# A change to a kernel

A Trainium2 kernel in Tile for eight cores. Each change is traced through the code before it is run; then its result is given, and at the end why.

## The inputs

From the reference program:

~~~python
kernel_name = 'mk_adj_resnorm_d4_adj_r2_ca4e2f'
~~~

The reference program's inputs, by name, type and shape, before any split over the cores:

~~~text
x: bfloat16 [1354, 256]
adj: bfloat16 [1354, 1354]
L0_gnn_weight: bfloat16 [256, 256]
L1_gnn_W_sa: bfloat16 [256, 256]
L1_gnn_a_sa: bfloat16 [1, 512]
L1_gnn_W_gcnb: bfloat16 [256, 256]
L1_gnn_b_gcnb: bfloat16 [256]
L1_gnn_Wa: bfloat16 [1, 512]
L1_gnn_ba: bfloat16 [1]
L1_gnn_Wb: bfloat16 [1, 512]
L1_gnn_bb: bfloat16 [1]
L2_gnn_W: bfloat16 [256, 256]
L2_gnn_b: bfloat16 [256]
L3_gnn_W_stack: bfloat16 [2, 256, 512]
~~~

## The kernel

This version passes the check below.

~~~python
import numpy as np
import concourse.bass as bass
from concourse import mybir
from concourse.masks import make_identity
A = mybir.AluOpType
F = mybir.ActivationFunctionType
BF = mybir.dt.bfloat16
F32 = mybir.dt.float32
X = mybir.AxisListType.X
ET = mybir.EngineType
NK = 11
PB = 42
KB = 112
L = 128 + PB
TAIL = 1242
BIG = 1e30
EPS = 1e-5
COL = [128 * k for k in range(8)] + [1024, 1136, TAIL]
KP = [128] * 8 + [KB] * 3
TILES = ((0, 128), (1, PB))
BANKS = ((0, 3), (3, 6), (6, 8), (8, 11))
def input_shard_spec():
    return {}
def kernel(tc, ins, outs):
    nc = tc.nc
    V, S, G, PE, SP = nc.vector, nc.scalar, nc.gpsimd, nc.tensor, nc.sync
    x, adj, out = ins["x"], ins["adj"], outs[0]
    pid = SP.partition_id()
    vtab = np.ones((8, PB, 1), np.float32)
    for c in range(8):
        for r in range(14):
            if 14 * c + r < 6:
                vtab[c, 28 + r, 0] = 0.0
    vt_dram = nc.inline_tensor(vtab, name="own_valid")
    from contextlib import ExitStack
    with ExitStack() as es:
        cst = es.enter_context(tc.sbuf_pool(name="cst", bufs=1))
        wk = es.enter_context(tc.sbuf_pool(name="wk", bufs=2))
        psd = es.enter_context(tc.psum_pool(name="psd", bufs=1))
        pss = es.enter_context(tc.psum_pool(name="pss", bufs=7))
        def ct(shape, dt, name):
            return cst.tile(shape, dt, name=name)
        def ps(bf=False):
            if bf:
                return pss.tile([128, 1024], BF, name="ps")
            return pss.tile([128, 512], F32, name="ps")
        XA, XB, XTA, XTB = {}, {}, {}, {}
        for n in (1, 2):
            XA[n] = ct([128, 2, 8, 128], BF, f"xga{n}")
        for n in (3, 4, 5):
            XA[n] = ct([128, 8, 256], BF, f"xga{n}")
        for n in (1, 2, 3, 4, 5):
            XB[n] = ct([KB, 3, 256], BF, f"xgb{n}")
        for n in (3, 4):
            XTA[n] = ct([128, 2, 8, 128], BF, f"xtga{n}")
            XTB[n] = ct([128, 2, 3, KB], BF, f"xtgb{n}")
        srgA = ct([128, 8, 2], F32, "srgA")
        srgB = ct([KB, 3, 2], F32, "srgB")
        cdA = ct([128, 8], F32, "cdA")
        cdB = ct([PB, 8], F32, "cdB")
        shared = [t[:] for d in (XA, XB, XTA, XTB) for t in d.values()] + [srgA[:], srgB[:], cdA[:], cdB[:]]
        cc = es.enter_context(tc.collective(replica_groups=[list(range(8))], shared_outs=shared, sems=26))
        es.enter_context(tc.manual_schedule(engines={ET.PE, ET.Activation, ET.DVE, ET.Pool, ET.SP}))
        sems = iter(cc.sems)
        def bcast(dst, src, pat, rearrange=False):
            s = next(sems)
            kw = {"rearrange": pat} if rearrange else {"repeat": pat}
            inc = cc.remote_dma_broadcast_einops(dst, src, remote_sem=s, sizes={"r": 14} if "r)" in pat else None, **kw)
            cc.wait_inc(s, inc, acquire=[dst])
        w0 = ct([128, 2, 256], BF, "w0")
        xa = ct([128, NK, 256], BF, "xa")
        ar = ct([128, 1354], BF, "ar")
        br = ct([PB, 1354], BF, "br")
        x0 = ct([128, 2, 256], BF, "x0")
        adjv = adj[1024:1248, :].rearrange("(k c r) n -> c k r n", c=8, r=14)
        adjt = adj[TAIL:1354, :].rearrange("(c r) n -> c r n", r=14)
        xv = x[1024:1248, :].rearrange("(k c r) n -> c k r n", c=8, r=14)
        xt = x[TAIL:1354, :].rearrange("(c r) n -> c r n", r=14)
        wsa = ct([128, 2, 256], BF, "wsa")
        abc = ct([128, 512], BF, "abc")
        S.preload_act_table_set("exp_and_others")
        S.dma_start(out=w0[:], in_=ins["L0_gnn_weight"].rearrange("(h p) f -> p h f", p=128))
        S.dma_start(out=xa[:, 0:4, :], in_=x[0:512, :].rearrange("(k p) f -> p k f", p=128))
        SP.dma_start(out=ar[:, 0:768], in_=adj[bass.ds(pid * 128, 128), 0:768])
        SP.dma_start(out=br[0:28, :], in_=adjv[bass.ds(pid, 1), :, :, :])
        SP.dma_start(out=br[28:42, :], in_=adjt[bass.ds(pid, 1), :, :])
        SP.dma_start(out=ar[:, 768:1354], in_=adj[bass.ds(pid * 128, 128), 768:1354])
        SP.dma_start(out=xa[:, 4:8, :], in_=x[512:1024, :].rearrange("(k p) f -> p k f", p=128))
        SP.dma_start(out=xa[0:KB, 8:10, :], in_=x[1024:1248, :].rearrange("(k p) f -> p k f", p=KB))
        SP.dma_start(out=xa[0:KB, 10, :], in_=x[TAIL:1354, :])
        SP.dma_start(out=wsa[:], in_=ins["L1_gnn_W_sa"].rearrange("(h p) f -> p h f", p=128))
        SP.dma_start(out=abc[:], in_=ins["L1_gnn_a_sa"][:, :].broadcast_to([128, 512]))
        SP.dma_start(out=x0[:, 0, :], in_=x[bass.ds(pid * 128, 128), :])
        SP.dma_start(out=x0[0:28, 1, :], in_=xv[bass.ds(pid, 1), :, :, :])
        SP.dma_start(out=x0[28:42, 1, :], in_=xt[bass.ds(pid, 1), :, :])
        ownv = ct([PB, 1], F32, "ownv")
        SP.dma_start(out=ownv[:], in_=vt_dram[bass.ds(pid, 1), :, :])
        zer = ct([128, 512], BF, "zer")
        V.memset(zer[:], 0.0)
        ident = ct([128, 128], BF, "ident")
        make_identity(nc, ident[:])
        adjT = ct([128, NK, L], BF, "adjT")
        V.memset(adjT[96:128, 8:11, :], 0.0)
        onesb = ct([128, 128], BF, "onesb")
        V.memset(onesb[:], 1.0)
        vones = ct([128, 128], BF, "vones")
        V.memset(vones[:], 1.0)
        V.memset(vones[0:6, :], 0.0)
        epsc = ct([128, 1], F32, "epsc")
        V.memset(epsc[:], EPS)
        mhalf = ct([128, 1], F32, "mhalf")
        V.memset(mhalf[:], -0.5)
        srs = ct([128, 2], F32, "srs")
        V.memset(srs[:, 0:1], 1.0)
        V.memset(srs[:, 1:2], -0.01)
        rcd = ct([128, 2], F32, "rcd")
        w3 = ct([128, 2, 2, 512], BF, "w3")
        SP.dma_start(out=w3[:], in_=ins["L3_gnn_W_stack"].rearrange("l (h p) f -> p l h f", p=128))
        wb = ct([128, 2, 258], BF, "wb")
        SP.dma_start(out=wb[:, :, 0:256], in_=ins["L1_gnn_W_gcnb"].rearrange("(h p) f -> p h f", p=128))
        wab = ct([128, 4, 2], BF, "wab")
        SP.dma_start(out=wab[:, :, 0:1], in_=ins["L1_gnn_Wa"].rearrange("o (q p) -> p q o", p=128))
        SP.dma_start(out=wab[:, :, 1:2], in_=ins["L1_gnn_Wb"].rearrange("o (q p) -> p q o", p=128))
        bias1 = ct([128, 258], BF, "bias1")
        G.memset(bias1[:], 0.0)
        SP.dma_start(out=bias1[0:1, 0:256], in_=ins["L1_gnn_b_gcnb"][:].unsqueeze(0))
        SP.dma_start(out=bias1[0:1, 256:257], in_=ins["L1_gnn_ba"][:].unsqueeze(0))
        SP.dma_start(out=bias1[0:1, 257:258], in_=ins["L1_gnn_bb"][:].unsqueeze(0))
        w2 = ct([128, 2, 256], BF, "w2")
        SP.dma_start(out=w2[:], in_=ins["L2_gnn_W"].rearrange("(h p) f -> p h f", p=128))
        b2 = ct([128, 256], BF, "b2")
        SP.dma_start(out=b2[:], in_=ins["L2_gnn_b"][:].unsqueeze(0).broadcast_to([128, 256]))
        c128 = ct([128, 1], F32, "c128")
        V.memset(c128[:], 1.0 / 128)
        arm = ct([128, 1354], BF, "arm")
        brm = ct([PB, 1354], BF, "brm")
        bigm = ct([128, NK, L], BF, "bigm")
        maskT = ct([128, NK, L], BF, "maskT")
        dg = ct([128, 2, 128], BF, "dg")
        V.memset(dg[:, 1, 0:PB], 0.0)
        dummy = psd.tile([128, 512], F32, name="dummy")
        def fill(n, N=512):
            for _ in range(n):
                PE.matmul(dummy[:, 0:N], lhsT=zer[:, 0:128], rhs=zer[:, 0:N], start=True, stop=True, skip_group_check=True)
        fill(7)
        ba = ct([128, NK, 256], BF, "ba")
        V.tensor_scalar(out=ba[:, 0:4, :], in0=xa[:, 0:4, :], scalar1=0.0, scalar2=None, op0=A.is_gt)
        V.tensor_scalar(out=brm[:], in0=br[:], scalar1=0.0, scalar2=None, op0=A.not_equal)
        sw = ct([128, 2, 256], BF, "sw")
        S.activation(sw[:], w0[:], F.Sign)
        bwT = ct([128, 2, 256], BF, "bwT")
        pt = ps(True)
        for h in range(2):
            for q in range(2):
                PE.transpose(pt[:, h * 256 + q * 128:h * 256 + q * 128 + 128], sw[:, q, h * 128:h * 128 + 128], ident[:])
        S.copy(bwT[:].rearrange("p h f -> p (h f)"), pt[:, 0:512])
        for gi, (k0, k1) in enumerate(BANKS):
            pt = ps(True)
            Pk = KP[k0]
            for k in range(k0, k1):
                o = (k - k0) * L
                PE.transpose(pt[0:Pk, o:o + 128], ar[:, COL[k]:COL[k] + Pk], ident[:])
            for k in range(k0, k1):
                o = (k - k0) * L
                PE.transpose(pt[0:Pk, o + 128:o + L], br[:, COL[k]:COL[k] + Pk], ident[0:PB, 0:PB])
            dst = adjT[0:Pk, k0:k1, :].rearrange("p k i -> p (k i)")
            n = (k1 - k0) * L
            if gi % 2 == 0:
                V.tensor_copy(dst, pt[0:Pk, 0:n])
                if gi == 0:
                    V.tensor_scalar(out=ba[:, 4:8, :], in0=xa[:, 4:8, :], scalar1=0.0, scalar2=None, op0=A.is_gt)
                else:
                    V.tensor_scalar(out=ba[0:KB, 8:11, :], in0=xa[0:KB, 8:11, :], scalar1=0.0, scalar2=None, op0=A.is_gt)
            else:
                S.copy(dst, pt[0:Pk, 0:n])
        V.memset(adjT[0:6, 10, :], 0.0)
        def aggmm(pt, h, k, lhs, mat):
            PE.matmul(pt[h][:, 0:L], lhsT=lhs, rhs=mat[0:KP[k], k, :],
                      start=(k == 0), stop=(k == NK - 1), skip_group_check=True)
        def pair():
            return ps(), ps()
        def evac2(pt, name):
            st = wk.tile([128, L], BF, name=name + "0"), wk.tile([128, L], BF, name=name + "1")
            V.tensor_copy(st[0][:], pt[0][:, 0:L])
            S.copy(st[1][:], pt[1][:, 0:L])
            return st
        def dense(st, t, w_of, n, extra=None):
            P = TILES[t][1]
            pt = ps()
            for h in range(2):
                PE.matmul(pt[0:P, 0:n], lhsT=st[h][:, 128 * t:128 * t + P], rhs=w_of(h),
                          start=(h == 0), stop=(h == 1 and extra is None), skip_group_check=True)
            if extra is not None:
                extra(pt, P, t)
            return pt
        def wt(shape, dt, name):
            return wk.tile(shape, dt, name=name)
        def ln_stats(y, t, P):
            st = wt([128, 6], F32, f"bst{t}")
            mv = wt([128, 2], F32, f"bmv{t}")
            V.bn_stats(st[0:P], y)
            return st, mv
        def ln_aggr(st, mv, t, P, pool):
            rs = wt([128, 1], F32, f"brs{t}")
            V.bn_aggr(mv[0:P], st[0:P])
            if pool:
                V.tensor_scalar(out=mv[0:P, 1:2], in0=mv[0:P, 1:2], scalar1=EPS, scalar2=None, op0=A.add)
                G.tensor_tensor(out=rs[0:P], in0=mv[0:P, 1:2], in1=mhalf[0:P], op=A.pow)
            else:
                S.activation(rs[0:P], mv[0:P, 1:2], F.Ln, bias=epsc[0:P])
                S.activation(rs[0:P], rs[0:P], F.Exp, scale=-0.5)
            return rs
        def ln_apply(y, mv, rs, P, dst):
            V.tensor_scalar(out=dst, in0=y, scalar1=mv[0:P, 0:1], scalar2=rs[0:P], op0=A.subtract, op1=A.mult)
        def tv(T, t, h):
            P = TILES[t][1]
            return T[:, 256 * t + h * P:256 * t + (h + 1) * P]
        def pe_T(xs, t, pt=None):
            P = TILES[t][1]
            pt = pt or ps(True)
            for h in range(2):
                PE.transpose(pt[:, h * P:h * P + P], xs[0:P, t, h * 128:h * 128 + 128], ident[0:P, 0:P])
            return pt
        M = ct([128, 2, 2, 256], BF, "M")
        def m_T(l):
            wT = wt([128, 4, 256], BF, "wT")
            for g in range(2):
                pt = ps(True)
                for q in range(2):
                    for h in range(2):
                        PE.transpose(pt[:, q * 256 + h * 128:q * 256 + h * 128 + 128],
                                     w3[:, l, h, (2 * g + q) * 128:(2 * g + q) * 128 + 128], ident[:])
                dst = wT[:, 2 * g:2 * g + 2, :].rearrange("p a b -> p (a b)")
                S.copy(dst, pt[:, 0:512])
            return wT
        def m_mm(l, wT):
            pt = ps()
            for h in range(2):
                for q in range(2):
                    PE.matmul(pt[:, h * 256:h * 256 + 256], lhsT=wT[:, q, h * 128:h * 128 + 128], rhs=wT[:, 2 + q, :],
                              start=(h == 0 and q == 0), stop=(q == 1), skip_group_check=True)
            return pt
        def m_ev(l, pt):
            S.copy(M[:, l].rearrange("p a b -> p (a b)"), pt[:])
        wlr = ct([128, 2, 2], F32, "wlr")
        junk = ct([128, 256], F32, "junk")
        wlb = ct([128, 2, 128], BF, "wlb")
        wrc = ct([128, 2, 1], BF, "wrc")
        p0 = pair()
        for k in range(NK):
            for h in range(2):
                aggmm(p0, h, k, ba[0:KP[k], k, h * 128:h * 128 + 128], adjT)
        def wvec(s, hs=(0, 1)):
            for h in hs:
                V.tensor_tensor_reduce(out=junk[:], in0=wsa[:, h, :], in1=abc[:, s * 256:s * 256 + 256],
                                       op0=A.mult, op1=A.add, scale=1.0, scalar=0.0, accum_out=wlr[:, h, s:s + 1])
        wvec(1)
        V.tensor_copy(wrc[:], wlr[:, :, 1:2])
        t0 = evac2(p0, "aggs")
        ownvb = ct([PB, 1], BF, "ownvb")
        V.tensor_copy(ownvb[:], ownv[:])
        fill(3)
        po = [dense(t0, t, lambda h: bwT[:, h, :], 256) for t in range(2)]
        wT0 = m_T(0)
        fill(1)
        cds = ct([128, NK], F32, "cds")
        x1 = ct([128, 2, 256], BF, "x1")
        x1T = ct([128, 340], BF, "x1T")
        sro = ct([128, 2, 2], F32, "sro")
        srr = ct([128, 2], F32, "srr")
        y = [wt([128, 256], F32, f"y{t}") for t in range(2)]
        def y_l0(t, P):
            V.scalar_tensor_tensor(out=y[t][0:P], in0=po[t][0:P, 0:256], scalar=0.0, in1=x0[0:P, t, :], op0=A.max, op1=A.add)
        psr = {}
        def sr_mm(t, P):
            for h in range(2):
                PE.matmul(psr[t][0:P, 0:1], lhsT=tv(x1T, t, h), rhs=wrc[:, h, :], start=(h == 0), stop=(h == 1), skip_group_check=True)
        def sr_out(t, P):
            V.tensor_scalar(out=sro[0:P, t, :], in0=srs[0:P], scalar1=psr[t][0:P, 0:1], scalar2=None, op0=A.mult)
        def wl_b(h):
            V.tensor_scalar(out=wlb[:, h, :], in0=onesb[:], scalar1=wlr[:, h, 0:1], scalar2=None, op0=A.mult)
        ptA = ps(True)
        psl = ps()
        psr[0] = ps()
        ptB = ps(True)
        psr[1] = ps()
        pT = pair()
        pU = pair()
        pR = ps()
        pBt = [ps(), ps()]
        def x1k(k, h):
            return XA[1][:, h, k, :] if k < 8 else XB[1][:, k - 8, h * 128:h * 128 + 128]
        def T_mm(h, ks):
            for k in ks:
                aggmm(pT, h, k, x1k(k, h), adjT)
        def sl_mm(t, P):
            for h in range(2):
                PE.matmul(psl[:, 128 * t:128 * t + P], lhsT=wlb[:, h, :], rhs=tv(x1T, t, h), start=(h == 0 and t == 0), stop=(h == 1), skip_group_check=True)
        y_l0(0, 128)
        stA, mvA = ln_stats(y[0][:], 0, 128)
        rsA = ln_aggr(stA, mvA, 0, 128, True)
        y_l0(1, PB)
        wvec(0, (0,))
        ln_apply(y[0][:], mvA, rsA, 128, x1[:, 0, :])
        bcast(XA[1][:, 0], x1[:, 0, 0:128], "R p f -> S p R f")
        bcast(XA[1][:, 1], x1[:, 0, 128:256], "R p f -> S p R f")
        pt = pe_T(x1, 0, ptA)
        S.copy(x1T[:, 0:256], pt[:, 0:256])
        stB, mvB = ln_stats(y[1][0:PB], 1, PB)
        rsB = ln_aggr(stB, mvB, 1, PB, True)
        wvec(0, (1,))
        wl_b(0)
        wl_b(1)
        fill(2)
        sr_mm(0, 128)
        sl_mm(0, 128)
        sr_out(0, 128)
        bcast(srgA[:], sro[:, 0, :], "R p f -> S p R f")
        T_mm(0, range(8))
        ln_apply(y[1][0:PB], mvB, rsB, PB, x1[0:PB, 1, :])
        pt = pe_T(x1, 1, ptB)
        S.copy(x1T[:, 256:340], pt[:, 0:84])
        bcast(XB[1][:], x1[0:PB, 1, :], "R (k r) f -> S (R r) k f")
        V.tensor_scalar(out=bigm[:], in0=adjT[:], scalar1=0.0, scalar2=BIG, op0=A.is_equal, op1=A.mult)
        T_mm(1, range(4))
        sl_mm(1, PB)
        sr_mm(1, PB)
        slb = ct([128, L], F32, "slb")
        S.copy(slb[:], psl[:, 0:L])
        eg = ct([128, L], F32, "eg")
        for t, P in TILES:
            PE.matmul(pBt[t][0:P, 0:258], lhsT=onesb[:, 0:P], rhs=bias1[:], start=True, stop=False, skip_group_check=True)
            for h in range(2):
                PE.matmul(pBt[t][0:P, 256:258], lhsT=tv(x1T, t, h), rhs=wab[:, 2 + h, :], start=False, stop=False, skip_group_check=True)
        T_mm(1, range(4, 8))
        for h in range(2):
            T_mm(h, range(8, NK))
        eT = ct([128, NK, L], BF, "eT")
        for k in range(NK):
            K = KP[k]
            u = wk.tile([128, L], F32, name="u", bufs=4)
            sg = srgA[:, k, :] if k < 8 else srgB[:, k - 8, :]
            V.scalar_tensor_tensor(out=u[0:K], in0=slb[0:K], scalar=sg[:, 0:1], in1=bigm[0:K, k, :], op0=A.add, op1=A.max)
            S.activation(eT[0:K, k, :], u[0:K], F.Exp, bias=sg[:, 1:2], scale=-0.99)
            if k == 1:
                sr_out(1, PB)
                bcast(srgB[:], sro[0:PB, 1, :], "R (k r) f -> S (R r) k f")
            if k == 3:
                V.tensor_copy(wb[:, :, 256:258], wab[:, 0:2, :])
            PE.matmul(pR[:, 0:L], lhsT=onesb[0:K, :], rhs=eT[0:K, k, :], start=(k == 0), stop=(k == NK - 1), skip_group_check=True)
            for kk in ([k - 1] if k > 0 else []) + ([k] if k == NK - 1 else []):
                for h in range(2):
                    aggmm(pU, h, kk, x1k(kk, h), eT)
        Ts = wk.tile([128, L], BF, name="aggs0"), wk.tile([128, L], BF, name="aggs1")
        for h in range(2):
            V.tensor_copy(Ts[h][:], pT[h][:, 0:L])
        S.activation(eg[:], slb[:], F.Exp, scale=0.01)
        def pb_mm(t, P):
            for h in range(2):
                PE.matmul(pBt[t][0:P, 0:258], lhsT=Ts[h][:, 128 * t:128 * t + P], rhs=wb[:, h, :], start=False, stop=(h == 1), skip_group_check=True)
        pb_mm(0, 128)
        pb_mm(1, PB)
        V.tensor_scalar(out=maskT[:], in0=adjT[:], scalar1=0.0, scalar2=None, op0=A.not_equal)
        V.tensor_scalar(out=arm[:], in0=ar[:], scalar1=0.0, scalar2=None, op0=A.not_equal)
        Rrow = ct([128, L], F32, "Rrow")
        V.scalar_tensor_tensor(out=Rrow[:], in0=eg[:], scalar=EPS, in1=pR[:, 0:L], op0=A.mult, op1=A.add)
        Us = evac2(pU, "aggs2")
        def row_to_cols(pt, row):
            for t, P in TILES:
                PE.matmul(pt[0:P, t:t + 1], lhsT=row[:, 128 * t:128 * t + P], rhs=c128[:], start=(t == 0), stop=True, skip_group_check=True)
        pRc = ps()
        row_to_cols(pRc, Rrow)
        pAt = [dense(Us, t, lambda h: wsa[:, h, :], 256) for t in range(2)]
        th, cab, zb, rr = {}, {}, {}, {}
        for t, P in TILES:
            th[t] = wt([128, 2], F32, f"th{t}")
            cab[t] = wt([128, 2], F32, f"cab{t}")
            zb[t] = wt([128, 256], F32, f"zb{t}")
            rr[t] = wt([128, 1], F32, f"rr{t}")
        def gate(t, P):
            S.activation(th[t][0:P], pBt[t][0:P, 256:258], F.Tanh, scale=0.5)
            V.tensor_scalar(out=cab[t][0:P, 1:2], in0=th[t][0:P, 1:2], scalar1=1.0, scalar2=None, op0=A.add)
            S.activation(zb[t][0:P], pBt[t][0:P, 0:256], F.Copy, scale=cab[t][0:P, 1:2])
            V.reciprocal(rr[t][0:P], pRc[0:P, t:t + 1])
            V.scalar_tensor_tensor(out=cab[t][0:P, 0:1], in0=th[t][0:P, 0:1], scalar=1.0, in1=rr[t][0:P], op0=A.add, op1=A.mult)
        gate(0, 128)
        gate(1, PB)
        x2 = ct([128, 2, 256], BF, "x2")
        pM0 = m_mm(0, wT0)
        pDr = ps()
        for k in range(NK):
            PE.matmul(pDr[:, 0:L], lhsT=onesb[0:KP[k], :], rhs=maskT[0:KP[k], k, :], start=(k == 0), stop=(k == NK - 1), skip_group_check=True)
        Drow = ct([128, L], F32, "Drow")
        pD = ps()
        pC = ps()
        fill(2)
        for k in range(NK):
            PE.matmul(pC[0:KP[k], k:k + 1], lhsT=arm[:, COL[k]:COL[k] + KP[k]], rhs=onesb[:, 0:1], start=(k == 0), stop=False, skip_group_check=True)
        for k in range(NK):
            PE.matmul(pC[0:KP[k], k:k + 1], lhsT=brm[:, COL[k]:COL[k] + KP[k]], rhs=ownvb[:], start=False, stop=True, skip_group_check=True)
        y = [wt([128, 256], F32, f"y{t}") for t in range(2)]
        tz = [wt([128, 256], F32, f"tz{t}") for t in range(2)]
        def z_l1(t, P):
            V.scalar_tensor_tensor(out=zb[t][0:P], in0=pAt[t][0:P, 0:256], scalar=cab[t][0:P, 0:1], in1=zb[t][0:P], op0=A.mult, op1=A.add)
            S.activation(tz[t][0:P], zb[t][0:P], F.Tanh, scale=0.25)
        def y_l1(t, P):
            V.scalar_tensor_tensor(out=y[t][0:P], in0=tz[t][0:P], scalar=0.5, in1=x1[0:P, t, :], op0=A.mult, op1=A.add)
        z_l1(0, 128)
        z_l1(1, PB)
        S.copy(Drow[:], pDr[:, 0:L])
        row_to_cols(pD, Drow)
        S.copy(cds[:, 0:8], pC[:, 0:8])
        S.copy(cds[0:KB, 8:11], pC[0:KB, 8:11])
        m_ev(0, pM0)
        S.preload_act_table_set("natural_log_exp_and_others")
        fill(2)
        y_l1(0, 128)
        stA, mvA = ln_stats(y[0][:], 0, 128)
        rsA = ln_aggr(stA, mvA, 0, 128, True)
        y_l1(1, PB)
        ln_apply(y[0][:], mvA, rsA, 128, x2[:, 0, :])
        for h in range(2):
            bcast(XA[2][:, h], x2[:, 0, h * 128:h * 128 + 128], "R p f -> S p R f")
        stB, mvB = ln_stats(y[1][0:PB], 1, PB)
        rsB = ln_aggr(stB, mvB, 1, PB, True)
        bcast(cdA[:], cds[:, 0:8], "R p S -> S p R", rearrange=True)
        bcast(cdB[:], cds[0:KB, 8:11], "R (S r) k -> S (k r) R", rearrange=True)
        ln_apply(y[1][0:PB], mvB, rsB, PB, x2[0:PB, 1, :])
        bcast(XB[2][:], x2[0:PB, 1, :], "R (k r) f -> S (R r) k f")
        def x2k(k, h):
            return XA[2][:, h, k, :] if k < 8 else XB[2][:, k - 8, h * 128:h * 128 + 128]
        V.tensor_reduce(out=rcd[:, 0:1], in_=cdA[:], axis=X, op=A.add)
        V.tensor_reduce(out=rcd[0:PB, 1:2], in_=cdB[:], axis=X, op=A.add)
        V.reciprocal(rcd[:, 0:1], rcd[:, 0:1])
        V.reciprocal(rcd[0:PB, 1:2], rcd[0:PB, 1:2])
        base = ct([128, 2, 256], F32, "base")
        for t, P in TILES:
            dd = wt([128, 1], F32, f"dd{t}")
            V.tensor_tensor(out=dd[0:P], in0=rcd[0:P, t:t + 1], in1=pD[0:P, t:t + 1], op=A.mult)
            V.scalar_tensor_tensor(out=base[0:P, t, :], in0=b2[0:P], scalar=dd[0:P], in1=x2[0:P, t, :], op0=A.mult, op1=A.add)
        pY = pair()
        for h in range(2):
            for k in range(8):
                aggmm(pY, h, k, x2k(k, h), maskT)
        for h in range(2):
            for k in range(8, NK):
                aggmm(pY, h, k, x2k(k, h), maskT)
        Ys = evac2(pY, "aggs")
        po = [dense(Ys, t, lambda h: w2[:, h, :], 256) for t in range(2)]
        fill(1)
        x3 = ct([128, 2, 256], BF, "x3")
        x3T = ct([128, 340], BF, "x3T")
        y = [wt([128, 256], F32, f"y{t}") for t in range(2)]
        def y_l2(t, P):
            V.scalar_tensor_tensor(out=y[t][0:P], in0=po[t][0:P, 0:256], scalar=rcd[0:P, t:t + 1], in1=base[0:P, t, :], op0=A.mult, op1=A.add)
        def emit_T(n, xs, xT, t):
            pt = pe_T(xs, t)
            if t == 0:
                S.copy(xT[:, 0:128], pt[:, 0:128])
                bcast(XTA[n][:, 0], xT[:, 0:128], "R p i -> S p R i")
                S.copy(xT[:, 128:256], pt[:, 128:256])
                bcast(XTA[n][:, 1], xT[:, 128:256], "R p i -> S p R i")
            else:
                S.copy(xT[:, 256:340], pt[:, 0:84])
                bcast(XTB[n][:], xT[:, 256:340].rearrange("p (h i) -> p h i", h=2), "R p h (k r) -> S p h k (R r)")
        def emit_N(n, xs):
            bcast(XA[n][:], xs[:, 0, :], "R p f -> S p R f")
            bcast(XB[n][:], xs[0:PB, 1, :], "R (k r) f -> S (R r) k f")
        qT = {n: [ct([128, L], BF, f"qT{n}{g}") for g in range(2)] for n in (3, 4)}
        def q_A(l, n, xsT):
            pq = pair()
            for g in range(2):
                for h in range(2):
                    PE.matmul(pq[g][:, 0:128], lhsT=M[:, l, h, g * 128:g * 128 + 128], rhs=tv(xsT, 0, h), start=(h == 0), stop=(h == 1), skip_group_check=True)
            return pq
        def q_Aev(n, pq):
            V.tensor_copy(qT[n][0][:, 0:128], pq[0][:, 0:128])
            S.copy(qT[n][1][:, 0:128], pq[1][:, 0:128])
        def q_B(l, n, xsT):
            pq = pair()
            for g in range(2):
                for h in range(2):
                    PE.matmul(pq[g][:, 0:PB], lhsT=M[:, l, h, g * 128:g * 128 + 128], rhs=tv(xsT, 1, h), start=(h == 0), stop=(h == 1), skip_group_check=True)
            V.tensor_copy(qT[n][0][:, 128:L], pq[0][:, 0:PB])
            S.copy(qT[n][1][:, 128:L], pq[1][:, 0:PB])
        y_l2(0, 128)
        fill(5)
        stA, mvA = ln_stats(y[0][:], 0, 128)
        rsA = ln_aggr(stA, mvA, 0, 128, False)
        y_l2(1, PB)
        stB, mvB = ln_stats(y[1][0:PB], 1, PB)
        ln_apply(y[0][:], mvA, rsA, 128, x3[:, 0, :])
        rsB = wt([128, 1], F32, "brs1")
        V.bn_aggr(mvB[0:PB], stB[0:PB])
        S.activation(rsB[0:PB], mvB[0:PB, 1:2], F.Ln, bias=epsc[0:PB])
        pt = pe_T(x3, 0)
        S.copy(x3T[:, 0:128], pt[:, 0:128])
        bcast(XTA[3][:, 0], x3T[:, 0:128], "R p i -> S p R i")
        S.activation(rsB[0:PB], rsB[0:PB], F.Exp, scale=-0.5)
        S.copy(x3T[:, 128:256], pt[:, 128:256])
        bcast(XTA[3][:, 1], x3T[:, 128:256], "R p i -> S p R i")
        pq = q_A(0, 3, x3T)
        ln_apply(y[1][0:PB], mvB, rsB, PB, x3[0:PB, 1, :])
        fill(2)
        q_Aev(3, pq)
        emit_T(3, x3, x3T, 1)
        q_B(0, 3, x3T)
        fill(2)
        emit_N(3, x3)
        def gat(l, n, xs, xsT, during, emit, extra=None):
            sc = [ps() for _ in range(4)]
            def score(k, h):
                b = next(i for i, (k0, k1) in enumerate(BANKS) if k0 <= k < k1)
                o = (k - BANKS[b][0]) * L
                lhs = XTA[n][:, h, k, :] if k < 8 else XTB[n][:, h, k - 8, :]
                PE.matmul(sc[b][0:KP[k], o:o + L], lhsT=lhs, rhs=qT[n][h][:],
                          start=(h == 0 and k == BANKS[b][0]), stop=False, skip_group_check=True)
            for h in range(2):
                for k in range(8):
                    score(k, h)
            for h in range(2):
                for k in range(8, NK):
                    score(k, h)
            c1 = wt([128, 3 * L], BF, "c1")
            mp = wt([128, L], BF, "mp")
            m2 = wt([128, L], BF, "m2")
            def rmax(dst, b, K):
                w = (BANKS[b][1] - BANKS[b][0]) * L
                V.tensor_reduce(out=dst[0:K], in_=sc[b][0:K, 0:w].rearrange("p (k i) -> p i k", i=L), axis=X, op=A.max)
            def tmax(o, a, b):
                V.tensor_tensor(out=o, in0=a, in1=b, op=A.max)
            rmax(mp, 0, 128)
            S.copy(c1[:], sc[1][:, 0:3 * L])
            rmax(m2, 2, 128)
            c3 = wt([128, 3 * L], BF, "c3")
            S.copy(c3[0:KB], sc[3][0:KB, 0:3 * L])
            tmax(c1[:, 0:L], c1[:, 0:L], c1[:, L:2 * L])
            tmax(mp[:], mp[:], m2[:])
            tmax(c1[:, 0:L], c1[:, 0:L], c1[:, 2 * L:3 * L])
            tmax(mp[:], mp[:], c1[:, 0:L])
            tmax(c3[0:KB, 0:L], c3[0:KB, 0:L], c3[0:KB, L:2 * L])
            tmax(mp[0:KB], mp[0:KB], c3[0:KB, 2 * L:3 * L])
            tmax(mp[0:KB], mp[0:KB], c3[0:KB, 0:L])
            during()
            mrow = wt([128, 2], F32, "mrow")
            pm = ps(True), ps(True)
            for t, P in TILES:
                PE.transpose(pm[t][0:P, 0:128], mp[:, 128 * t:128 * t + P], ident[:])
            fill(2)
            for t, P in TILES:
                V.tensor_reduce(out=mrow[0:P, t:t + 1], in_=pm[t][0:P, 0:128], axis=X, op=A.max)
            for t, P in TILES:
                V.tensor_scalar(out=dg[0:P, t, 0:P], in0=ident[0:P, 0:P], scalar1=mrow[0:P, t:t + 1], scalar2=-1.0, op0=A.mult, op1=A.mult)
            def madd(b):
                nk = BANKS[b][1] - BANKS[b][0]
                K = KP[BANKS[b][0]]
                for t, P in TILES:
                    PE.matmul(sc[b][0:K, 0:nk * L].rearrange("p (k i) -> p k i", i=L)[:, :, 128 * t:128 * t + P],
                              lhsT=onesb[:, 0:K], rhs=dg[:, t, 0:P].unsqueeze(1).broadcast_to([128, nk, P]),
                              start=False, stop=True, skip_group_check=True)
            for b in (2, 0, 1):
                madd(b)
            ex = wt([128, NK, L], BF, "ex")
            am = wt([128, NK, L], BF, "am")
            pX = pair()
            pS = ps()
            es = {b: wt([128, L], BF, f"es{b}") for b in range(4)}
            def expo(b):
                k0, k1 = BANKS[b]
                K = KP[k0]
                S.activation(ex[0:K, k0:k1, :].rearrange("p k i -> p (k i)"), sc[b][0:K, 0:(k1 - k0) * L], F.Exp)
            def amask(b):
                k0, k1 = BANKS[b]
                K = KP[k0]
                V.tensor_tensor(out=am[0:K, k0:k1, :], in0=ex[0:K, k0:k1, :], in1=adjT[0:K, k0:k1, :], op=A.mult)
            def esum(eng, b, k, K=128):
                k0 = BANKS[b][0]
                a = ex[0:K, k0, :] if k == k0 + 1 else es[b][0:K]
                eng.tensor_tensor(out=es[b][0:K], in0=a, in1=ex[0:K, k, :], op=A.add)
            def s_mm(rhs, vc, K=128, start=False, stop=False):
                PE.matmul(pS[:, 0:L], lhsT=vc[0:K, :], rhs=rhs, start=start, stop=stop, skip_group_check=True)
            def x_mm(b, hs=(0, 1)):
                for k in range(*BANKS[b]):
                    for h in hs:
                        lhs = XA[n][:, k, h * 128:h * 128 + 128] if k < 8 else XB[n][:, k - 8, h * 128:h * 128 + 128]
                        PE.matmul(pX[h][:, 0:L], lhsT=lhs, rhs=am[0:KP[k], k, :], start=(k == 6), stop=(k == NK - 1), skip_group_check=True)
            expo(2)
            amask(2)
            madd(3)
            expo(0)
            esum(V, 2, 7)
            amask(0)
            esum(G, 0, 1)
            esum(G, 0, 2)
            x_mm(2)
            s_mm(es[2][:], onesb, start=True)
            expo(1)
            amask(1)
            expo(3)
            esum(V, 1, 4)
            amask(3)
            esum(V, 1, 5)
            esum(V, 3, 9, KB)
            x_mm(0)
            x_mm(1)
            s_mm(es[0][:], onesb)
            s_mm(ex[0:KB, 10, :], vones, KB)
            s_mm(es[1][:], onesb)
            s_mm(es[3][0:KB], onesb, KB, stop=True)
            x_mm(3, (0,))
            x_mm(3, (1,))
            rS = wt([128, L], F32, "rS")
            S.activation(rS[:], pS[:, 0:L], F.Ln)
            S.activation(rS[:], rS[:], F.Exp, scale=-1.0)
            aX = wt([128, L], BF, "aggs0"), wt([128, L], BF, "aggs1")
            for h in range(2):
                V.tensor_tensor(out=aX[h][:], in0=pX[h][:, 0:L], in1=rS[:], op=A.mult)
            cols = [(0, 0, 128), (0, 128, 256)]
            if extra is not None:
                cols += cols
            cols.append((1, 0, 256))
            nq = len(cols)
            po = [ps() for _ in cols]
            def resid(q, src, start):
                t, c0, c1_ = cols[q]
                P = TILES[t][1]
                PE.matmul(po[q][0:P, 0:c1_ - c0], lhsT=ident[0:P, 0:P], rhs=src[0:P, t, c0:c1_], start=start, stop=False, skip_group_check=True)
            for q in range(nq):
                resid(q, xs, True)
                if q in (2, 3) and nq == 5:
                    resid(q, extra, False)
            for qs in ((0, 1), range(2, nq)):
                for h in range(2):
                    for q in qs:
                        t, c0, c1_ = cols[q]
                        P = TILES[t][1]
                        PE.matmul(po[q][0:P, 0:c1_ - c0], lhsT=aX[h][:, 128 * t:128 * t + P], rhs=w3[:, l, h, c0:c1_],
                                  start=False, stop=(h == 1), skip_group_check=True)
            emit(po)
        x4 = ct([128, 2, 256], BF, "x4")
        x4T = ct([128, 340], BF, "x4T")
        def neg(dst, zz):
            S.activation(dst, zz, F.Relu, scale=-0.99)
        def prep1():
            wT1 = m_T(1)
            pM1 = m_mm(1, wT1)
            m_ev(1, pM1)
            fill(1)
        def emit4(po):
            zn = [wt([128, 256], F32, f"y{t}") for t in range(2)]
            neg(zn[0][:, 0:128], po[0][:, 0:128])
            V.tensor_scalar(out=zn[0][:, 128:256], in0=po[1][:, 0:128], scalar1=0.01, scalar2=None, op0=A.mult)
            V.tensor_tensor(out=x4[:, 0, 0:128], in0=po[0][:, 0:128], in1=zn[0][:, 0:128], op=A.add)
            V.tensor_tensor(out=x4[:, 0, 128:256], in0=po[1][:, 0:128], in1=zn[0][:, 128:256], op=A.max)
            neg(zn[1][0:PB], po[2][0:PB, 0:256])
            V.tensor_tensor(out=x4[0:PB, 1, :], in0=po[2][0:PB, 0:256], in1=zn[1][0:PB], op=A.add)
            fill(2)
            emit_T(4, x4, x4T, 0)
            pq = q_A(1, 4, x4T)
            emit_T(4, x4, x4T, 1)
            fill(2)
            q_Aev(4, pq)
            q_B(1, 4, x4T)
            fill(1)
            emit_N(4, x4)
        gat(0, 3, x3, x3T, prep1, emit4)
        x6 = ct([128, 2, 256], BF, "x6")
        def emit5(po):
            y = [wt([128, 256], F32, f"y{t}") for t in range(2)]
            st = wt([128, 2, 6], F32, "bst2")
            mvA = wt([128, 2], F32, "bmv0")
            neg(y[0][:, 0:128], po[0][:, 0:128])
            neg(y[0][:, 128:256], po[1][:, 0:128])
            neg(y[1][0:PB], po[4][0:PB, 0:256])
            V.tensor_tensor(out=y[0][:, 0:128], in0=po[2][:, 0:128], in1=y[0][:, 0:128], op=A.add)
            V.tensor_tensor(out=y[0][:, 128:256], in0=po[3][:, 0:128], in1=y[0][:, 128:256], op=A.add)
            V.bn_stats(st[:, 0, :], y[0][:, 0:128])
            V.bn_stats(st[:, 1, :], y[0][:, 128:256])
            rsA = ln_aggr(st, mvA, 0, 128, False)
            V.tensor_tensor(out=y[1][0:PB], in0=po[4][0:PB, 0:256], in1=y[1][0:PB], op=A.add)
            G.tensor_tensor(out=y[1][0:PB], in0=y[1][0:PB], in1=x3[0:PB, 1, :], op=A.add)
            ln_apply(y[0][:], mvA, rsA, 128, x6[:, 0, :])
            for q in (0, 32, 64, 96):
                bcast(XA[5][q:q + 32], x6[q:q + 32, 0, :], "R p f -> S p R f")
            stB, mvB = ln_stats(y[1][0:PB], 1, PB)
            rsB = ln_aggr(stB, mvB, 1, PB, False)
            ln_apply(y[1][0:PB], mvB, rsB, PB, x6[0:PB, 1, :])
            bcast(XB[5][:], x6[0:PB, 1, :], "R (k r) f -> S (R r) k f")
        gat(1, 4, x4, x4T, lambda: fill(5), emit5, x3)
        ov = out[0:1024, :].rearrange("(k p) f -> p k f", p=128)
        for q in (0, 32, 64, 96):
            (S if q % 64 else SP).dma_start(out=ov[q:q + 32], in_=XA[5][q:q + 32])
        SP.dma_start(out=out[1024:1248, :].rearrange("(k p) f -> p k f", p=KB), in_=XB[5][:, 0:2, :])
        S.dma_start(out=out[1248:1354, :], in_=XB[5][6:KB, 2, :])
~~~

## The check

Each version is built for the chip and then run in the instruction-level simulator with its race detector on. The run must end, and the outputs must be finite and agree with the reference within bounds. A version can fail by a data race, a semaphore race, a deadlock, NaN or inf, wrong values, a read of memory that it has not written, or a refusal by the build. The simulator fills memory that was never written with NaN and refuses most reads of bytes that still belong to an earlier tile. Tile gives a tile its slot at its first write; tiles of one tag take their slots in the order in which the code first writes them, while other ready work may be reordered; a deadlock over slots is found when the kernel is built.

## Change 1, to the kernel above

~~~diff
--- before.py
+++ after.py
@@ -222,9 +222,9 @@
                 PE.transpose(pt[:, h * P:h * P + P], xs[0:P, t, h * 128:h * 128 + 128], ident[0:P, 0:P])
             return pt
         M = ct([128, 2, 2, 256], BF, "M")
-        def m_T(l):
-            wT = wt([128, 4, 256], BF, "wT")
-            for g in range(2):
+        def m_T(l, gs=(0, 1), wT=None):
+            wT = wT or wt([128, 4, 256], BF, "wT")
+            for g in gs:
                 pt = ps(True)
                 for q in range(2):
                     for h in range(2):
@@ -254,15 +254,16 @@
             for h in hs:
                 V.tensor_tensor_reduce(out=junk[:], in0=wsa[:, h, :], in1=abc[:, s * 256:s * 256 + 256],
                                        op0=A.mult, op1=A.add, scale=1.0, scalar=0.0, accum_out=wlr[:, h, s:s + 1])
-        wvec(1)
+        wvec(1, (0,))
+        t0 = evac2(p0, "aggs")
+        wvec(1, (1,))
         V.tensor_copy(wrc[:], wlr[:, :, 1:2])
-        t0 = evac2(p0, "aggs")
         ownvb = ct([PB, 1], BF, "ownvb")
         V.tensor_copy(ownvb[:], ownv[:])
-        fill(3)
+        fill(1)
         po = [dense(t0, t, lambda h: bwT[:, h, :], 256) for t in range(2)]
         wT0 = m_T(0)
-        fill(1)
+        fill(2)
         cds = ct([128, NK], F32, "cds")
         x1 = ct([128, 2, 256], BF, "x1")
         x1T = ct([128, 340], BF, "x1T")
@@ -301,12 +302,15 @@
         rsA = ln_aggr(stA, mvA, 0, 128, True)
         y_l0(1, PB)
         wvec(0, (0,))
-        ln_apply(y[0][:], mvA, rsA, 128, x1[:, 0, :])
+        def half(y, mv, rs, dst, h):
+            ln_apply(y[0][:, h * 128:h * 128 + 128], mv, rs, 128, dst[:, 0, h * 128:h * 128 + 128])
+        half(y, mvA, rsA, x1, 0)
         bcast(XA[1][:, 0], x1[:, 0, 0:128], "R p f -> S p R f")
+        stB, mvB = ln_stats(y[1][0:PB], 1, PB)
+        half(y, mvA, rsA, x1, 1)
         bcast(XA[1][:, 1], x1[:, 0, 128:256], "R p f -> S p R f")
         pt = pe_T(x1, 0, ptA)
         S.copy(x1T[:, 0:256], pt[:, 0:256])
-        stB, mvB = ln_stats(y[1][0:PB], 1, PB)
         rsB = ln_aggr(stB, mvB, 1, PB, True)
         wvec(0, (1,))
         wl_b(0)
@@ -316,13 +320,13 @@
         sl_mm(0, 128)
         sr_out(0, 128)
         bcast(srgA[:], sro[:, 0, :], "R p f -> S p R f")
-        T_mm(0, range(8))
+        T_mm(0, range(3))
         ln_apply(y[1][0:PB], mvB, rsB, PB, x1[0:PB, 1, :])
         pt = pe_T(x1, 1, ptB)
         S.copy(x1T[:, 256:340], pt[:, 0:84])
         bcast(XB[1][:], x1[0:PB, 1, :], "R (k r) f -> S (R r) k f")
         V.tensor_scalar(out=bigm[:], in0=adjT[:], scalar1=0.0, scalar2=BIG, op0=A.is_equal, op1=A.mult)
-        T_mm(1, range(4))
+        T_mm(0, range(3, 8))
         sl_mm(1, PB)
         sr_mm(1, PB)
         slb = ct([128, L], F32, "slb")
@@ -332,7 +336,7 @@
             PE.matmul(pBt[t][0:P, 0:258], lhsT=onesb[:, 0:P], rhs=bias1[:], start=True, stop=False, skip_group_check=True)
             for h in range(2):
                 PE.matmul(pBt[t][0:P, 256:258], lhsT=tv(x1T, t, h), rhs=wab[:, 2 + h, :], start=False, stop=False, skip_group_check=True)
-        T_mm(1, range(4, 8))
+        T_mm(1, range(8))
         for h in range(2):
             T_mm(h, range(8, NK))
         eT = ct([128, NK, L], BF, "eT")
@@ -361,7 +365,6 @@
         pb_mm(0, 128)
         pb_mm(1, PB)
         V.tensor_scalar(out=maskT[:], in0=adjT[:], scalar1=0.0, scalar2=None, op0=A.not_equal)
-        V.tensor_scalar(out=arm[:], in0=ar[:], scalar1=0.0, scalar2=None, op0=A.not_equal)
         Rrow = ct([128, L], F32, "Rrow")
         V.scalar_tensor_tensor(out=Rrow[:], in0=eg[:], scalar=EPS, in1=pR[:, 0:L], op0=A.mult, op1=A.add)
         Us = evac2(pU, "aggs2")
@@ -384,7 +387,6 @@
             V.reciprocal(rr[t][0:P], pRc[0:P, t:t + 1])
             V.scalar_tensor_tensor(out=cab[t][0:P, 0:1], in0=th[t][0:P, 0:1], scalar=1.0, in1=rr[t][0:P], op0=A.add, op1=A.mult)
         gate(0, 128)
-        gate(1, PB)
         x2 = ct([128, 2, 256], BF, "x2")
         pM0 = m_mm(0, wT0)
         pDr = ps()
@@ -406,6 +408,10 @@
         def y_l1(t, P):
             V.scalar_tensor_tensor(out=y[t][0:P], in0=tz[t][0:P], scalar=0.5, in1=x1[0:P, t, :], op0=A.mult, op1=A.add)
         z_l1(0, 128)
+        gate(1, PB)
+        V.tensor_scalar(out=arm[:], in0=ar[:], scalar1=0.0, scalar2=None, op0=A.not_equal)
+        y_l1(0, 128)
+        stA, mvA = ln_stats(y[0][:], 0, 128)
         z_l1(1, PB)
         S.copy(Drow[:], pDr[:, 0:L])
         row_to_cols(pD, Drow)
@@ -414,14 +420,13 @@
         m_ev(0, pM0)
         S.preload_act_table_set("natural_log_exp_and_others")
         fill(2)
-        y_l1(0, 128)
-        stA, mvA = ln_stats(y[0][:], 0, 128)
         rsA = ln_aggr(stA, mvA, 0, 128, True)
         y_l1(1, PB)
-        ln_apply(y[0][:], mvA, rsA, 128, x2[:, 0, :])
-        for h in range(2):
-            bcast(XA[2][:, h], x2[:, 0, h * 128:h * 128 + 128], "R p f -> S p R f")
         stB, mvB = ln_stats(y[1][0:PB], 1, PB)
+        half(y, mvA, rsA, x2, 0)
+        bcast(XA[2][:, 0], x2[:, 0, 0:128], "R p f -> S p R f")
+        half(y, mvA, rsA, x2, 1)
+        bcast(XA[2][:, 1], x2[:, 0, 128:256], "R p f -> S p R f")
         rsB = ln_aggr(stB, mvB, 1, PB, True)
         bcast(cdA[:], cds[:, 0:8], "R p S -> S p R", rearrange=True)
         bcast(cdB[:], cds[0:KB, 8:11], "R (S r) k -> S (k r) R", rearrange=True)
@@ -434,10 +439,12 @@
         V.reciprocal(rcd[:, 0:1], rcd[:, 0:1])
         V.reciprocal(rcd[0:PB, 1:2], rcd[0:PB, 1:2])
         base = ct([128, 2, 256], F32, "base")
+        dd = [wt([128, 1], F32, f"dd{t}") for t in range(2)]
+        def base_l2(t, P):
+            V.scalar_tensor_tensor(out=base[0:P, t, :], in0=b2[0:P], scalar=dd[t][0:P], in1=x2[0:P, t, :], op0=A.mult, op1=A.add)
         for t, P in TILES:
-            dd = wt([128, 1], F32, f"dd{t}")
-            V.tensor_tensor(out=dd[0:P], in0=rcd[0:P, t:t + 1], in1=pD[0:P, t:t + 1], op=A.mult)
-            V.scalar_tensor_tensor(out=base[0:P, t, :], in0=b2[0:P], scalar=dd[0:P], in1=x2[0:P, t, :], op0=A.mult, op1=A.add)
+            V.tensor_tensor(out=dd[t][0:P], in0=rcd[0:P, t:t + 1], in1=pD[0:P, t:t + 1], op=A.mult)
+        base_l2(0, 128)
         pY = pair()
         for h in range(2):
             for k in range(8):
@@ -446,6 +453,7 @@
             for k in range(8, NK):
                 aggmm(pY, h, k, x2k(k, h), maskT)
         Ys = evac2(pY, "aggs")
+        base_l2(1, PB)
         po = [dense(Ys, t, lambda h: w2[:, h, :], 256) for t in range(2)]
         fill(1)
         x3 = ct([128, 2, 256], BF, "x3")
@@ -453,59 +461,50 @@
         y = [wt([128, 256], F32, f"y{t}") for t in range(2)]
         def y_l2(t, P):
             V.scalar_tensor_tensor(out=y[t][0:P], in0=po[t][0:P, 0:256], scalar=rcd[0:P, t:t + 1], in1=base[0:P, t, :], op0=A.mult, op1=A.add)
-        def emit_T(n, xs, xT, t):
-            pt = pe_T(xs, t)
-            if t == 0:
-                S.copy(xT[:, 0:128], pt[:, 0:128])
-                bcast(XTA[n][:, 0], xT[:, 0:128], "R p i -> S p R i")
-                S.copy(xT[:, 128:256], pt[:, 128:256])
-                bcast(XTA[n][:, 1], xT[:, 128:256], "R p i -> S p R i")
-            else:
-                S.copy(xT[:, 256:340], pt[:, 0:84])
-                bcast(XTB[n][:], xT[:, 256:340].rearrange("p (h i) -> p h i", h=2), "R p h (k r) -> S p h k (R r)")
+        def T_A(n, xT, pt):
+            for h in range(2):
+                S.copy(xT[:, h * 128:h * 128 + 128], pt[:, h * 128:h * 128 + 128])
+                bcast(XTA[n][:, h], xT[:, h * 128:h * 128 + 128], "R p i -> S p R i")
+        def T_B(n, xT, pt):
+            S.copy(xT[:, 256:340], pt[:, 0:84])
+            bcast(XTB[n][:], xT[:, 256:340].rearrange("p (h i) -> p h i", h=2), "R p h (k r) -> S p h k (R r)")
         def emit_N(n, xs):
             bcast(XA[n][:], xs[:, 0, :], "R p f -> S p R f")
             bcast(XB[n][:], xs[0:PB, 1, :], "R (k r) f -> S (R r) k f")
         qT = {n: [ct([128, L], BF, f"qT{n}{g}") for g in range(2)] for n in (3, 4)}
-        def q_A(l, n, xsT):
-            pq = pair()
+        def q_mm(l, xsT, pq, t):
+            P = TILES[t][1]
             for g in range(2):
                 for h in range(2):
-                    PE.matmul(pq[g][:, 0:128], lhsT=M[:, l, h, g * 128:g * 128 + 128], rhs=tv(xsT, 0, h), start=(h == 0), stop=(h == 1), skip_group_check=True)
-            return pq
-        def q_Aev(n, pq):
-            V.tensor_copy(qT[n][0][:, 0:128], pq[0][:, 0:128])
-            S.copy(qT[n][1][:, 0:128], pq[1][:, 0:128])
-        def q_B(l, n, xsT):
-            pq = pair()
-            for g in range(2):
-                for h in range(2):
-                    PE.matmul(pq[g][:, 0:PB], lhsT=M[:, l, h, g * 128:g * 128 + 128], rhs=tv(xsT, 1, h), start=(h == 0), stop=(h == 1), skip_group_check=True)
-            V.tensor_copy(qT[n][0][:, 128:L], pq[0][:, 0:PB])
-            S.copy(qT[n][1][:, 128:L], pq[1][:, 0:PB])
+                    PE.matmul(pq[g][:, 128 * t:128 * t + P], lhsT=M[:, l, h, g * 128:g * 128 + 128], rhs=tv(xsT, t, h), start=(h == 0 and t == 0), stop=(h == 1), skip_group_check=True)
+        def q_ev(n, pq):
+            V.tensor_copy(qT[n][0][:], pq[0][:, 0:L])
+            S.copy(qT[n][1][:], pq[1][:, 0:L])
         y_l2(0, 128)
         fill(5)
         stA, mvA = ln_stats(y[0][:], 0, 128)
         rsA = ln_aggr(stA, mvA, 0, 128, False)
         y_l2(1, PB)
+        half(y, mvA, rsA, x3, 0)
         stB, mvB = ln_stats(y[1][0:PB], 1, PB)
-        ln_apply(y[0][:], mvA, rsA, 128, x3[:, 0, :])
         rsB = wt([128, 1], F32, "brs1")
+        half(y, mvA, rsA, x3, 1)
         V.bn_aggr(mvB[0:PB], stB[0:PB])
-        S.activation(rsB[0:PB], mvB[0:PB, 1:2], F.Ln, bias=epsc[0:PB])
         pt = pe_T(x3, 0)
         S.copy(x3T[:, 0:128], pt[:, 0:128])
         bcast(XTA[3][:, 0], x3T[:, 0:128], "R p i -> S p R i")
-        S.activation(rsB[0:PB], rsB[0:PB], F.Exp, scale=-0.5)
+        S.activation(rsB[0:PB], mvB[0:PB, 1:2], F.Ln, bias=epsc[0:PB])
         S.copy(x3T[:, 128:256], pt[:, 128:256])
         bcast(XTA[3][:, 1], x3T[:, 128:256], "R p i -> S p R i")
-        pq = q_A(0, 3, x3T)
+        S.activation(rsB[0:PB], rsB[0:PB], F.Exp, scale=-0.5)
+        pq = pair()
+        q_mm(0, x3T, pq, 0)
         ln_apply(y[1][0:PB], mvB, rsB, PB, x3[0:PB, 1, :])
-        fill(2)
-        q_Aev(3, pq)
-        emit_T(3, x3, x3T, 1)
-        q_B(0, 3, x3T)
-        fill(2)
+        pt = pe_T(x3, 1)
+        T_B(3, x3T, pt)
+        q_mm(0, x3T, pq, 1)
+        q_ev(3, pq)
+        wT1 = m_T(1)
         emit_N(3, x3)
         def gat(l, n, xs, xsT, during, emit, extra=None):
             sc = [ps() for _ in range(4)]
@@ -579,8 +578,8 @@
                 eng.tensor_tensor(out=es[b][0:K], in0=a, in1=ex[0:K, k, :], op=A.add)
             def s_mm(rhs, vc, K=128, start=False, stop=False):
                 PE.matmul(pS[:, 0:L], lhsT=vc[0:K, :], rhs=rhs, start=start, stop=stop, skip_group_check=True)
-            def x_mm(b, hs=(0, 1)):
-                for k in range(*BANKS[b]):
+            def x_mm(b, hs=(0, 1), ks=None):
+                for k in ks or range(*BANKS[b]):
                     for h in hs:
                         lhs = XA[n][:, k, h * 128:h * 128 + 128] if k < 8 else XB[n][:, k - 8, h * 128:h * 128 + 128]
                         PE.matmul(pX[h][:, 0:L], lhsT=lhs, rhs=am[0:KP[k], k, :], start=(k == 6), stop=(k == NK - 1), skip_group_check=True)
@@ -598,15 +597,16 @@
             amask(1)
             expo(3)
             esum(V, 1, 4)
+            esum(V, 3, 9, KB)
+            esum(V, 1, 5)
             amask(3)
-            esum(V, 1, 5)
-            esum(V, 3, 9, KB)
             x_mm(0)
-            x_mm(1)
+            x_mm(1, ks=(3, 4))
+            s_mm(ex[0:KB, 10, :], vones, KB)
             s_mm(es[0][:], onesb)
-            s_mm(ex[0:KB, 10, :], vones, KB)
-            s_mm(es[1][:], onesb)
-            s_mm(es[3][0:KB], onesb, KB, stop=True)
+            s_mm(es[3][0:KB], onesb, KB)
+            s_mm(es[1][:], onesb, stop=True)
+            x_mm(1, ks=(5,))
             x_mm(3, (0,))
             x_mm(3, (1,))
             rS = wt([128, L], F32, "rS")
@@ -615,10 +615,10 @@
             aX = wt([128, L], BF, "aggs0"), wt([128, L], BF, "aggs1")
             for h in range(2):
                 V.tensor_tensor(out=aX[h][:], in0=pX[h][:, 0:L], in1=rS[:], op=A.mult)
-            cols = [(0, 0, 128), (0, 128, 256)]
+            cols = [(0, 0, 128), (0, 128, 256), (1, 0, 256)]
             if extra is not None:
-                cols += cols
-            cols.append((1, 0, 256))
+                cols[2:2] = [(0, 0, 256)]
+                cols.append((1, 0, 256))
             nq = len(cols)
             po = [ps() for _ in cols]
             def resid(q, src, start):
@@ -627,9 +627,9 @@
                 PE.matmul(po[q][0:P, 0:c1_ - c0], lhsT=ident[0:P, 0:P], rhs=src[0:P, t, c0:c1_], start=start, stop=False, skip_group_check=True)
             for q in range(nq):
                 resid(q, xs, True)
-                if q in (2, 3) and nq == 5:
+                if extra is not None and q in (2, 4):
                     resid(q, extra, False)
-            for qs in ((0, 1), range(2, nq)):
+            for qs in ((0, 1, 2), (3,), (4,)) if extra is not None else ((0, 1), (2,)):
                 for h in range(2):
                     for q in qs:
                         t, c0, c1_ = cols[q]
@@ -641,11 +641,11 @@
         x4T = ct([128, 340], BF, "x4T")
         def neg(dst, zz):
             S.activation(dst, zz, F.Relu, scale=-0.99)
+        pM1 = []
         def prep1():
-            wT1 = m_T(1)
-            pM1 = m_mm(1, wT1)
-            m_ev(1, pM1)
-            fill(1)
+            pM1.append(m_mm(1, wT1))
+            m_ev(1, pM1[0])
+            fill(3)
         def emit4(po):
             zn = [wt([128, 256], F32, f"y{t}") for t in range(2)]
             neg(zn[0][:, 0:128], po[0][:, 0:128])
@@ -654,14 +654,17 @@
             V.tensor_tensor(out=x4[:, 0, 128:256], in0=po[1][:, 0:128], in1=zn[0][:, 128:256], op=A.max)
             neg(zn[1][0:PB], po[2][0:PB, 0:256])
             V.tensor_tensor(out=x4[0:PB, 1, :], in0=po[2][0:PB, 0:256], in1=zn[1][0:PB], op=A.add)
-            fill(2)
-            emit_T(4, x4, x4T, 0)
-            pq = q_A(1, 4, x4T)
-            emit_T(4, x4, x4T, 1)
-            fill(2)
-            q_Aev(4, pq)
-            q_B(1, 4, x4T)
             fill(1)
+            pt = pe_T(x4, 0)
+            T_A(4, x4T, pt)
+            fill(1)
+            pt = pe_T(x4, 1)
+            T_B(4, x4T, pt)
+            pq = pair()
+            q_mm(1, x4T, pq, 0)
+            q_mm(1, x4T, pq, 1)
+            q_ev(4, pq)
+            fill(3)
             emit_N(4, x4)
         gat(0, 3, x3, x3T, prep1, emit4)
         x6 = ct([128, 2, 256], BF, "x6")
@@ -671,14 +674,14 @@
             mvA = wt([128, 2], F32, "bmv0")
             neg(y[0][:, 0:128], po[0][:, 0:128])
             neg(y[0][:, 128:256], po[1][:, 0:128])
-            neg(y[1][0:PB], po[4][0:PB, 0:256])
-            V.tensor_tensor(out=y[0][:, 0:128], in0=po[2][:, 0:128], in1=y[0][:, 0:128], op=A.add)
-            V.tensor_tensor(out=y[0][:, 128:256], in0=po[3][:, 0:128], in1=y[0][:, 128:256], op=A.add)
+            neg(y[1][0:PB], po[3][0:PB, 0:256])
+            for h in range(2):
+                c = slice(128 * h, 128 * h + 128)
+                V.tensor_tensor(out=y[0][:, c], in0=po[2][:, c], in1=y[0][:, c], op=A.add)
             V.bn_stats(st[:, 0, :], y[0][:, 0:128])
             V.bn_stats(st[:, 1, :], y[0][:, 128:256])
             rsA = ln_aggr(st, mvA, 0, 128, False)
             V.tensor_tensor(out=y[1][0:PB], in0=po[4][0:PB, 0:256], in1=y[1][0:PB], op=A.add)
-            G.tensor_tensor(out=y[1][0:PB], in0=y[1][0:PB], in1=x3[0:PB, 1, :], op=A.add)
             ln_apply(y[0][:], mvA, rsA, 128, x6[:, 0, :])
             for q in (0, 32, 64, 96):
                 bcast(XA[5][q:q + 32], x6[q:q + 32, 0, :], "R p f -> S p R f")
~~~

### Trace

1. The hunks in order.
   - `m_T` gains `gs` and `wT`: tag `wT`, `ps` tiles.
   - `wvec(1)` is split around `evac2(p0, "aggs")`: `wlr`, `junk`, `wrc`. Fill counts change, on the `dummy` bank.
   - `half` splits `ln_apply` into two column halves, and `ln_stats` for block 1 moves: `x1`, `XA[1]`, `y`.
   - `T_mm` ranges are regrouped: banks of `pT`, matrix `adjT`.
   - The write of `arm` is removed from after `maskT`. `gate(1, PB)` is removed from after `gate(0, 128)`.
   - After `z_l1(0, 128)` come `gate(1, PB)`, the write of `arm`, `y_l1(0, 128)` and its `ln_stats`. The later copies of the last two go away.
   - `x2` is normalised in halves. `dd` becomes a list, and `base_l2` splits `base`.
   - `T_A`, `T_B`, `q_mm`, `q_ev` replace `emit_T`, `q_A`, `q_Aev`, `q_B`: `qT`, `pq` banks. `wT1 = m_T(1)` moves out of `prep1`.
   - In `gat`: `esum`, `x_mm` and `s_mm` are reordered, and `cols` is rearranged. `emit4` and `emit5` follow, with the `G.tensor_tensor` on `y[1]` removed.

2. `m_T(0)`: `wT = wT or wt(...)` meets None and allocates; `gs` is (0, 1), so both halves of `wT` are written as before. `wvec(1, (0,))` and `wvec(1, (1,))` fill `wlr[:, 0, 1]` and `wlr[:, 1, 1]` before `V.tensor_copy(wrc[:], wlr[:, :, 1:2])`. The copy still follows both, so this closes.

3. `half(y, mvA, rsA, x1, 0)` writes `x1[:, 0, 0:128]`, and the first broadcast reads just that. The second half writes 128:256 before the second broadcast and before `pe_T(x1, 0, ptA)`. `stB` is produced before `ln_aggr(stB, ...)`. Every byte read has its writer earlier.

4. Does the new `T_mm` grouping lose a start or run out of slots? `T_mm(0, range(3))` begins at k=0 with start; 3..7 follow, then 8..10, stopping at k=10. For h=1, 0..7 then 8..10. Each of the 11 products occurs once per h.
   By the k loop the long-lived banks are `pT` (2), `pBt` (2), `pR` and `pU` (2), which is 7 of `bufs=7`. `psl` is released by the `slb` copy. `psr[1]` is released by `sr_out(1, PB)` at k=1 on DVE, which waits only on `sr_mm(1, PB)`, already issued. The `pU` products begin at k=1 with kk=0, and DVE reaches `sr_out` without needing them: `u` has 4 buffers, freed by ACT. No cycle appears.

5. Slots after `gate(1)` moves: live at that point are `pBt[0]`, `pBt[1]`, `pRc`, `pAt[0]`, `pAt[1]`, then `pM0` and `pDr` make 7. `pC` needs an eighth. `gate(0, 128)` reads `pBt[0]` on ACT in both activations and then releases it, and it stands before. `pD` is first written in `row_to_cols(pD, Drow)`, after `z_l1(0)` has read `pAt[0]`. So `gate(1)` being late does not by itself hold the pool.

6. Who writes `arm` before its first read? It is allocated by `arm = ct([128, 1354], BF, "arm")` with no memset. Its only write was `V.tensor_scalar(out=arm[:], in0=ar[:], ..., op0=A.not_equal)`, after `maskT`. That line is deleted there and reinserted after `z_l1(0, 128)` and `gate(1, PB)`.
   The reads are `PE.matmul(pC[0:KP[k], k:k + 1], lhsT=arm[:, COL[k]:COL[k] + KP[k]], rhs=onesb[:, 0:1], ...)`. In the code, this loop comes after `pD = ps()`, `pC = ps()`, `fill(2)`, and before the `y = [...]`, `tz = [...]`, `def z_l1` and `def y_l1` lines, hence before `z_l1(0, 128)`.
   No hunk moves that loop. The hunk at 384 ends at `pDr = ps()`, and the hunk at 406 begins at the body of `y_l1`; the unchanged lines between hold both `pC` loops.

7. Could the later write still serve the earlier read? Dependencies are recorded as the instructions are traced. At k=0 the matmul reads `arm[:, 0:128]`, at k=5 `arm[:, 640:768]`, at k=10 `arm[:, 1242:1354]`, and none of these has a recorded writer. The later `tensor_scalar` is then a write after a read and is made to wait for the matmuls, not the reverse. The DVE engine also stands in `manual_schedule`, so the order as written is kept.
   No initial value exists: `arm` is a single-buffered constant tile under its own name, and nothing else writes it. All eleven matmuls therefore read unwritten memory on every schedule. `brm`, read in the next loop, is written early from `br`, so that one is sound.

8. Remaining places. `dd` and `base_l2`: both `dd[t]` are written first; `x2[0:PB, 1, :]` is ready. `base_l2(1, PB)` precedes `y_l2(1, PB)`. `q_mm` with t=0 uses start at h=0, clearing the bank's bits; t=1 uses start False into columns 128:170, whose bits are clear, so the Trainium skill's PSUM page gives overwrite at h=0 and add at h=1. Both outputs cover 128 partitions, so one region serves.

9. `gat`: `pX` starts at k=6 in `x_mm(2)`; k=3, 4 and 5 all appear before `x_mm(3)` ends at k=10. `pS` receives es[2] with start, ex[10], es[0], es[3], es[1] once each; es[1] is completed by `esum(V, 1, 5)`, es[3] by `esum(V, 3, 9, KB)`.
   With `extra`, `cols` is (0,0,128), (0,128,256), (0,0,256), (1,0,256), (1,0,256); `extra` is added for q=2 and 4, and `emit5` reads po[3] for the relu and po[4] for the sum. This replaces the removed `x3` addition. `prep1` uses `wT1`, written before the call. These close.

10. Forecast. The one fault is the read of `arm` before any write, certain on every schedule. NaN in `pC`, then `cds` and `rcd`, would be its consequence, but the unwritten read comes first, at the k=0 matmul of `pC`. The version is expected to fail as a read of memory that was never written.

Verdict before the run: it reads memory that it has not written, or goes out of bounds (chance of passing: 3 in 100).

### Result

The version read memory that it had not written, or went out of bounds.

~~~text
concourse.bass_interp.WorkerFailure: Worker process crashed during simulation: 1 (exit code 1), 2 (exit code 1), 3 (exit code 1), 4 (exit code 1), 5 (exit code 1), 6 (exit code 1), 7 (exit code 1), 8 (exit code 1)
Worker 1 raised RuntimeError: Attempt to read data for sbuf tensor arm_195 (id: 48) accessed memory that's uninitialized
(The other workers' errors are in this exception's `raised`, and on stderr.)
~~~

## Trying a fix

Steps 6 and 7 found this fault: the message's `arm_195` is the `arm` tile, read uninitialized by the first `pC` loop. A repair must write it before that loop; after `gate(0, 128)` suffices and still keeps it behind `Rrow`, `Us` and the first gate, as the change intends.

~~~diff
--- before.py
+++ after.py
@@ -388,4 +388,5 @@
             V.scalar_tensor_tensor(out=cab[t][0:P, 0:1], in0=th[t][0:P, 0:1], scalar=1.0, in1=rr[t][0:P], op0=A.add, op1=A.mult)
         gate(0, 128)
+        V.tensor_scalar(out=arm[:], in0=ar[:], scalar1=0.0, scalar2=None, op0=A.not_equal)
         x2 = ct([128, 2, 256], BF, "x2")
         pM0 = m_mm(0, wT0)
@@ -410,5 +411,4 @@
         z_l1(0, 128)
         gate(1, PB)
-        V.tensor_scalar(out=arm[:], in0=ar[:], scalar1=0.0, scalar2=None, op0=A.not_equal)
         y_l1(0, 128)
         stA, mvA = ln_stats(y[0][:], 0, 128)
~~~

The matmuls of `pC` now have a recorded writer of `arm`, which needs only `ar`. At `pC` the pool holds `pBt[1]`, `pRc`, both `pAt`, `pM0`, `pDr` and `pC`: seven, since `gate(0, 128)` frees `pBt[0]`. `pD` takes the bank freed by `z_l1(0, 128)`, so no cycle is seen. The remaining risk is a fault later in the change, such as in the merged `q_mm` banks or `emit5`, which the crash hid. Chance of passing: 90 in 100.

The patched version passed the check.

The run confirms that the early write serves the `pC` reads and that the late `gate(1, PB)` deadlocks nothing; the patched version was not run on a chip. The patch cures the fault. It gives up part of the change: on DVE the write of `arm` again stands ahead of `z_l1(0, 128)` and `gate(1, PB)`.

## Why change 1 failed

The deciding rule, that a version can fail by a read of memory that it has not written, comes from the check; the message shows that here the read of `arm` was refused. Before the change, the write of `arm` behind `maskT` protected the `pC` matmuls: they were traced after it, so Tile made them wait for it.

The fault is one that a chip would meet too (not run): `pC` would sum whatever bytes lay in `arm`, and through `cds` and the `cdA`, `cdB` broadcasts wrong column counts would enter `rcd` on every core.

The trace in hindsight. The forecast was right. Steps 6 and 7 decided it, and they hold but for one slip in step 6: the hunk at 406 begins at the line `def y_l1(t, P):`, not at its body, which changes nothing.

Step 5 is false in "Live at that point are `pBt[0]`, `pBt[1]`, `pRc`, `pAt[0]`, `pAt[1]`, then `pM0` and `pDr` make 7": `gate(0, 128)` stands before `pM0` and makes the last read of `pBt[0]`, so six remain for later code, `pBt[1]`, `pRc`, `pAt[0]`, `pAt[1]`, `pM0`, `pDr`, and `pC` takes the seventh. The step's own closing sentences rely on that release, and its conclusion stands: a deadlock over slots would have been found by the build. The patched version bears it out, since it keeps `gate(1, PB)` below the `pC` loops and passed.

To carry over. When a change moves the first write of a tile later in the code, whether or not the kernel is manually scheduled, find every read of the bytes it writes and check that the write's new place is still above the first one.
